# A change to a kernel

A Trainium2 kernel in raw Bass. Each change is traced through the code before it is run; then its result is given, and at the end why.

## The inputs

The reference program's inputs, by name, type and shape:

~~~text
L0_attn_x: float32 [4, 1024, 1024]
L0_attn_Wq: float32 [1024, 1024]
L0_attn_Wk: float32 [256, 1024]
L0_attn_Wv: float32 [256, 1024]
L0_attn_Wo: float32 [1024, 1024]
L0_ffn_in_gamma: float32 [1024]
L0_ffn_in_beta: float32 [1024]
L0_ffn_agg_w: float32 [1024, 1024]
L0_ffn_agg_b: float32 [1024]
L0_ffn_pn_gamma: float32 [1024]
L0_ffn_pn_beta: float32 [1024]
L0_ffn_d1_w: float32 [1024, 4096]
L0_ffn_d1_b: float32 [4096]
L0_ffn_d2_w: float32 [4096, 1024]
L0_ffn_d2_b: float32 [1024]
L0_ffn_bc_w: float32 [1024, 1024]
L0_ffn_bc_b: float32 [1024]
L0_ffn_gate_w: float32 [1024, 1024]
L0_ffn_gate_b: float32 [1024]
L0_ffn_out_gamma: float32 [1024]
L0_ffn_out_beta: float32 [1024]
~~~

## The kernel

This version passes the check below. Parts that the changes do not touch are left out, as marked.

~~~python
from contextlib import ExitStack
import concourse.bass as bass
from concourse import mybir
F32 = mybir.dt.float32
F32R = mybir.dt.float32r
ACT = mybir.ActivationFunctionType
ALU = mybir.AluOpType
AX = mybir.AxisListType
P = 128
B, T, C = 4, 1024, 1024
HEADS, KV, HS = 16, 4, 64
WINDOW, SINK = 512, 4
HID = 4096
KB = C // P
TB = T // P
HB = HID // P
BANK = 512
WB = WINDOW // P
PADDED = P + 4
# ... lines 20 to 27 left out
GROUP = HEADS // KV
UNITS = KV * TB
PT_SLOTS = 6
COLS = 32
# ... lines 32 to 34 left out
def after(n):
    return n + 1
# ... lines 37 to 45 left out
def ln_statistics(dve, ln, n, src, rows, st, mv):
    for half in range(2):
        last = dve.bn_stats(st[0:rows, half, :], src[:, half * BANK:(half + 1) * BANK])
# ... lines 49 to 51 left out
    dve.bn_aggr(mv[0:rows, :], st[0:rows, :, :]).then_inc(ln.var_done, 1)
def ln_rstd(pool, ln, n, mv, rstd, rows, eps, minus_half):
    pool.wait_ge(ln.var_done, n + 1)
    pool.tensor_tensor(rstd[0:rows, 1:2], mv[0:rows, 1:2], eps[0:rows, :], ALU.add).then_inc(ln.eps_added, 1)
# ... lines 56 to 77 left out
def taken_before(u):
    b, s = divmod(u, UNITS)
    whole = sum(taken_of(qb) for qb in range(TB))
    return (KV * b + s // TB) * whole + sum(taken_of(qb) for qb in range(s % TB))
def blocks_before(u):
    b, s = divmod(u, UNITS)
    whole = sum(blocks_of(qb) for qb in range(TB))
    return (KV * b + s // TB) * whole + sum(blocks_of(qb) for qb in range(s % TB))
# ... lines 86 to 93 left out
def unit_with_block(m):
    whole = sum(blocks_of(qb) for qb in range(TB))
    u, left = TB * (m // whole), m % whole
    while left >= blocks_of(u % TB):
# ... lines 98 to 103 stand in the diff
        return ctx.enter_context(nc.sbuf_tensor(name, shape, dt))
    def ps(name, cols):
        return ctx.enter_context(nc.psum_tensor(name, [P, cols], F32))
    def sem(name):
# ... lines 108 to 114 stand in the diff
    q = sb("q", [P, GROUP, T], F32R)
    q_hi, q_lo = q[:, 0:GROUP // 2, :], q[:, GROUP // 2:GROUP, :]
    probs = sb("probs", [P, 2 * GROUP, WIDTH])
    xn = [sb(f"xn{t}", [P, C])[:, :] for t in range(2)]
# ... lines 119 to 127 left out
    fw = [sb(f"fw{s}", [P, 4 * BANK]) for s in range(2)]
    rows = sb("rows", [P, BANK])
    small_rows = sb("small_rows", [P, C + 2 * P])
    thought = small_rows[0:B, 0:C]
    t_rows = small_rows[COLS:COLS + B, 0:C]
    bias_rows = small_rows[64:64 + B, 0:C]
    sink_rows = slice(64, 64 + SINKS)
    low_rows = slice(96, 96 + GROUP * SINK)
    v_raw = small_rows[:, C:C + 2 * P].rearrange("p (m n) -> p m n", m=2)
# ... lines 137 to 140 left out
    affine = sb("affine", [P, 4, KB])
    d1_bias = sb("d1_bias", [P, HB])
    h_pre = sb("h_pre", [P, HB, B])
    cols = sb("cols", [P, HB * B + COLS - B])
    cols_view = cols[:, 0:HB * B].rearrange("p (k b) -> p k b", b=B)
    probs_flat, pt_flat = probs[:, :, :].rearrange("p s n -> p (s n)"), pt[:, :, :, :].rearrange("p s h q -> p (s h q)")
    first_raw = [probs_flat[:, C * i:C * i + C] for i in range(5)]
    first_x = xn + [pt_flat[:, C * i:C * i + C] for i in range(3)]
# ... lines 149 to 155 stand in the diff
    x_loaded = [sem(f"x_loaded{s}") for s in range(2)]
    first_x_loaded = [sem(f"first_x{s}") for s in range(5)]
    first_raw_loaded = [sem(f"first_raw{s}") for s in range(5)]
    raw_loaded = [sem(f"raw_loaded{s}") for s in range(2)]
# ... lines 160 to 165 left out
    gate_high, gate_split, ahead_loaded = sem("gate_high"), sem("gate_split"), sem("ahead_loaded")
# ... lines 167 to 175 left out
    j_full, j_hi, j_taken = sem("j_full"), sem("j_hi"), sem("j_taken")
# ... lines 177 to 179 left out
    turned, pt_ready, pv_done, y_ready = sem("turned"), sem("pt_ready"), sem("pv_done"), sem("y_ready")
# ... lines 181 to 183 left out
    t_rows_ready, cols_scaled, cols_ready = sem("t_rows_ready"), sem("cols_scaled"), sem("cols_ready")
    hid_turned, hid_ready, gelu_done = sem("hid_turned"), sem("hid_ready"), sem("gelu_done")
    folded, biased, thought_ready = sem("folded"), sem("biased"), sem("thought_ready")
# ... lines 187 to 194 left out
    def fw_source(n):
# ... lines 196 to 200 left out
        if t < D1_TILES:
            return d1_view[t // KB, t % KB]
        return pairs_of[1][t - D1_TILES]
    TILES_AT = [{s: [] for s in range(UNITS)} for _ in range(B)]
    for b in range(B - 1):
        for t in range(D1_TILES):
            TILES_AT[b][2 + t].append(t)
        for t, s in enumerate((19, 20, 21, 22, 22, 23, 23, 24, 25, 26, 26, 27, 28, 29, 30, 31)):
            TILES_AT[b][s].append(D1_TILES + t)
    for t, s in enumerate((2, 3, 4, 5, 6, 7, 8, 9, 10, 10, 11, 11, 12, 12, 13, 14, 16, 17, 18, 19, 20, 20, 21, 21,
                           22, 22, 23, 23, 24, 24, 25, 26, 29, 29, 30, 30)):
        TILES_AT[B - 1][s].append(t)
# ... lines 213 to 218 stand in the diff
    STEPS = 3 * KB
    QUERIES = {0: (2, 0, 14), 1: (2, 14, STEPS), 2: (3, 0, 14), 3: (3, 14, STEPS),
               4: (4, 0, STEPS), 5: (5, 0, 14), 6: (5, 14, STEPS),
               8: (6, 0, STEPS), 9: (7, 0, 14), 10: (7, 14, STEPS),
# ... lines 223 to 255 left out
    ORDER = [("w", t, half) for t in FIRST[0:2] for half in range(2)]
# ... lines 257 to 271 left out
    NUMBER = {made: n for n, made in enumerate(ORDER)}
# ... lines 273 to 309 left out
    def sync(sp):
        def fw_load(n):
# ... lines 312 to 316 left out
            dst = fw[n % 2][:, :].rearrange("p (two n) -> p two n", two=2) if two else fw[n % 2][:, :]
            sp.dma_start(dst, fw_source(n)).then_inc(fw_loaded[n % 2], 16)
        def v_weights(slot):
            sp.wait_ge(w_stored[slot], 16 * (KV + 1))
# ... lines 321 to 326 left out
        def store_weights(t):
            slot = weight_slot(t)
            if t in FIRST:
                sp.wait_ge(j_taken, NUMBER["w", t, 1] + 1)
# ... lines 331 to 341 left out
        def wait_made(*made):
            sp.wait_ge(j_full, NUMBER[made] + 1)
        def store_y(u):
            b, s = divmod(u, UNITS)
            g, qb = unit_of(s)
            sp.wait_ge(y_ready, u + 1)
# ... lines 348 to 352 left out
        def load_gate(k):
            if k >= 2:
                sp.wait_ge(gate_split, k - 1)
# ... lines 356 to 358 left out
        def load_ahead():
            wait_made("q", B - 1, 4 * KV - 1)
            sp.wait_ge(xs_stored, 32 * TB * B)
            for t in range(2):
                for part in range(2):
                    sp.dma_start(w[:, t, part * C:part * C + C].bitcast(F32), XS[t, part, :, :]
                                 ).then_inc(ahead_loaded, 16)
# ... lines 366 to 368 left out
        sp.dma_start(thought, x[:, T - 1, :]).then_inc(last_loaded, 16)
        sp.dma_start(bias_rows, agg_b.partition_broadcast(B)).then_inc(bias_loaded, 16)
        for n, vec in enumerate((in_gamma, in_beta, pn_gamma, pn_beta)):
            sp.dma_start(vec_rows[KB * n:KB * n + KB, :], vec.rearrange("(k p) -> k p", p=P)).then_inc(small_loaded, 16)
        sp.dma_start(vec_rows[4 * KB:4 * KB + HB, :], d1_b.rearrange("(k p) -> k p", p=P)).then_inc(small_loaded, 16)
# ... lines 374 to 393 left out
        def store_x(b, t):
            if b:
                sp.wait_ge(x_taken, x_half(b, 2 * t + 1) + 1)
            else:
                sp.wait_ge(j_taken, NUMBER["x", 0, 2 * t + 1] + 1)
# ... lines 399 to 404 left out
        for b in range(B):
            for s in range(UNITS):
# ... lines 407 to 416 left out
                if b == 0:
                    if s == 1:
                        sp.wait_ge(thought_ready, 2)
# ... lines 420 to 426 left out
                if b == B - 1:
                    if s == 26:
                        load_ahead()
                    if s == FOLD_AT:
                        sp.wait_ge(thought_ready, 2 + 2 * B)
# ... lines 432 to 450 left out
        sp.wait_ge(thought_ready, 4 + 2 * B)
        for half in range(2):
            sp.dma_start(BC[:, half, :], t_rows).then_inc(bc_stored, 16)
        store_y(UNITS * B - 2)
    def gpsimd(pool):
# ... lines 456 to 494 left out
        def k_sinks(b, m):
            pool.wait_ge(j_taken, NUMBER["k", b, 2 * m] + 1)
# ... lines 497 to 500 left out
        def v_sinks(b):
            pool.wait_ge(j_taken, NUMBER["v", b, 0] + 1)
# ... lines 503 to 520 left out
        def merge_first(u):
# ... lines 522 to 524 left out
            pool.tensor_tensor(own, own, probs[:, slots, 0:P], ALU.add).then_inc(merged, 2)
# ... lines 526 to 572 left out
    def scalar(act):
# ... lines 574 to 576 left out
        def take_high(kind, b, n):
# ... lines 578 to 580 left out
            if kind == "w":
                if b < K0:
                    act.wait_ge(w_stored[weight_slot(b)], 16)
                dst, src = w[:, weight_slot(b), bass.ts(n, BANK)], bank
            elif kind == "x":
                t, half = divmod(n, 2)
                dst, src = x_hi[:, 4 * half:4 * half + 4, bass.ts(t, P)], bank.rearrange("p (k n) -> p k n", n=P)
            elif kind == "v":
                dst = v_parts(b, n)
                src = bank[:, KV * HS:2 * KV * HS].rearrange("p (m g d) -> p m g d", m=2, g=2)
            elif kind == "k":
                m, ch = divmod(n, 2)
                dst, src = k_hi[:, m, 4 * ch:4 * ch + 4, 0:P], bank.rearrange("p (k n) -> p k n", n=P)
            else:
                dst, src = q_hi[:, n % 2, bass.ts(n // 2 % 2, BANK)], bank
            act.activation(dst, src, ACT.Copy).then_inc(j_hi, 1)
        def turned_high(u, item, half):
            act.wait_ge(x_full, 2 * turned_no(item) + half + 1)
            if item[0] == "w":
                t = item[1]
                act.wait_ge(w_stored[weight_slot(t)], 16 * stores_before(t))
                dst, src = w[:, weight_slot(t), bass.ts(half, BANK)], x_bank(u, half)
            else:
# ... lines 604 to 606 left out
                dst = x_hi[:, 4 * half:4 * half + 4, bass.ts(t, P)]
                src = x_bank(u, half).rearrange("p (k n) -> p k n", n=P)
            act.activation(dst, src, ACT.Copy).then_inc(x_high, 1)
# ... lines 610 to 630 left out
        def step(b, s):
# ... lines 632 to 654 left out
            if b == B - 1:
                for k in GATE_AT.get(s, ()):
                    act.wait_ge(j_full, NUMBER["q", B - 1, 4 * KV - 1] + 1)
                    act.wait_ge(xs_stored, 32 * TB * B)
                    act.wait_ge(raw_gate_loaded[k % 2], 16 * (k // 2) + 16)
                    act.activation(x_hi[:, k, :], xn[k % 2], ACT.Copy).then_inc(gate_high, 1)
# ... lines 661 to 700 left out
    def tensor(pe):
        pe.wait_ge(ident_ready, 1)
        pe.wait_ge(fold_ready, 1)
        def turn_rows(n, blocks=range(KB)):
            if blocks[0] == 0:
                pe.wait_ge(t_rows_ready, n + 1)
                if n > 1:
                    pe.wait_ge(y_ready, UNITS * (n - 1) if n <= B else UNITS * (B - 1) + TURN_AT - 1)
# ... lines 709 to 720 left out
        def fold_rows(n):
            pe.wait_ge(rows_ready, n + 1)
            if 0 < n < 3 * B:
                pe.wait_ge(y_ready, UNITS * (n // 3) - 1)
            if n >= 3 * B:
                pe.wait_ge(y_ready, UNITS * (B - 1) + (FOLD_AT if n == 3 * B else BC_FOLD_AT) - 1)
# ... lines 727 to 729 left out
        def wait_bank(made):
            n = NUMBER[made]
            if n >= EARLY:
                pe.wait_ge(j_taken, n)
            elif n >= len(early_banks):
                pe.wait_ge(j_taken, n - len(early_banks) + 1)
# ... lines 736 to 773 left out
        def wait_x(b, n):
            if b:
                pe.wait_ge(x_taken, x_half(b, n) + 1)
            else:
                pe.wait_ge(j_taken, NUMBER["x", 0, n] + 1)
        def v_proj(b, t):
            wait_bank(("v", b, t))
            wait_x(b, 2 * t + 1)
            if t == 0 and b == 0:
                pe.wait_ge(j_taken, NUMBER["w", V0 + 1, 1] + 1)
            if t == 0 and b:
                for slot in range(2):
                    pe.wait_ge(w_loaded[slot], 16 * (KV + 1) * (b - 1) + 16)
# ... lines 787 to 793 left out
        def proj(kind, b, n, a, z):
            slot, ch = (n % 2, n // 2 % 2) if kind == "q" else (2, n % 2)
            if a == 0:
                wait_bank((kind, b, n))
                wait_x(b, TB * ch + TB - 1)
                t = 2 * (n // 4) + slot if kind == "q" else K0 + n // 2
                if b == 0 and t in FIRST:
                    pe.wait_ge(j_taken, NUMBER["w", t, 1] + 1)
                elif b == 0:
                    pe.wait_ge(x_taken, 2 * LATER_NO[t] + 2)
                elif kind == "q":
                    pe.wait_ge(w_loaded[slot], 16 * (KV + 1) * (b - 1) + 16 * (n // 4) + 32)
# ... lines 806 to 819 left out
        def scores(b, s, pair):
# ... lines 821 to 823 left out
            if u == 0:
                pe.wait_ge(j_taken, EARLY)
            elif s % 4 == 0:
                pe.wait_ge(j_taken, NUMBER["q", b, s // 2 + pair] + 1)
            if s % TB == 0 and g % 2 == 0 and pair == 0:
                pe.wait_ge(j_taken, NUMBER["k", b, g] + 1)
            if s % TB == 4 and g % 2 == 0 and pair == 0:
                pe.wait_ge(j_taken, NUMBER["k", b, g + 1] + 1)
            if s % TB == 1 and g % 2 == 0 and pair == 0:
                pe.wait_ge(k_sink_ready, 2 * b + g // 2 + 1)
            if u or pair:
                pe.wait_ge(masked, GROUP * u + 2 * pair)
            first, width = (qb - n + 1) * PADDED, width_of(qb)
            parts = 1 if width <= BANK else 2
# ... lines 838 to 873 left out
        def values(u):
# ... lines 875 to 877 left out
            if s == 0:
                pe.wait_ge(j_taken, NUMBER["v", b, TB - 1] + 1)
            if u:
                pe.wait_ge(y_ready, u)
# ... lines 882 to 885 left out
            if b == B - 1 and s + 1 == FOLD_AT:
                pe.wait_ge(biased, B)
            if b == B - 1 and s + 1 == TURN_AT:
                pe.wait_ge(cols_ready, 2 + B)
            if b == B - 1 and s + 1 == BC_FOLD_AT:
                pe.wait_ge(thought_ready, 4 + 2 * B)
            if last_step and b + 1 < B:
                pe.wait_ge(biased, b + 1)
# ... lines 894 to 913 left out
        def turn_hidden(b, s, half):
            pe.wait_ge(rows_ready, 1 + 3 * b + half + 1)
            pe.wait_ge(y_ready, UNITS * b + s - 1)
            for i in range(4):
                last = pe.transpose(f_ps[:, bass.ts(i, P)], rows[:, bass.ts(i, P)], ident[:, :])
            last.then_inc(hid_turned, 1)
        def ffn_step(b, s):
            if TILES_AT[b][s]:
                pe.wait_ge(y_ready, UNITS * b + s - 1)
            if s in HIDDEN_AT[b]:
                pe.wait_ge(hid_ready, 2 * b + HIDDEN_AT[b][s] + 1)
            for t in TILES_AT[b][s]:
                n = AGG_TILES + STEP_TILES * b + t
                first, last = t == TILES_AT[b][s][0], t == TILES_AT[b][s][-1]
                if t < D1_TILES:
                    if t == 0:
                        pe.wait_ge(cols_ready, 2 + b)
                    k = t % KB
                    ffn_tile(n, (k, k, k, k), first, last)
                else:
                    if t == D1_TILES:
                        pe.wait_ge(gelu_done, b + 1)
                    if t == STEP_TILES:
# ... lines 937 to 945 stand in the diff
                    turn_probs(u - 1, n)
            def fill(i):
# ... lines 948 to 953 stand in the diff
            if s == 1:
                turn_rows(1 + b, range(KB // 2))
            fill(0)
            if s == 1:
                turn_rows(1 + b, range(KB // 2, KB))
            if b == B - 1 and s == FOLD_AT:
# ... lines 960 to 963 left out
                fold_rows(1 + 3 * B)
            if s in HIDDEN_AT[b]:
                turn_hidden(b, s, HIDDEN_AT[b][s])
            ffn_step(b, s)
# ... lines 968 to 973 stand in the diff
                turn_later(u, turned_in(b, s))
            if u:
                values(u - 1)
            fill(3)
# ... lines 978 to 1000 left out
            square_tile(n, n, AGG_TILES)
            if n + 1 < AGG_TILES:
                proj("q", 0, 1, STEPS // 3 * n, STEPS // 3 * n + STEPS // 3)
# ... lines 1004 to 1009 stand in the diff
    def vector(dve):
        dve.memset(small_rows[:, :], 0.0).then_inc(rows_zeroed, 1)
        dve.wait_ge(ident_ready, 1)
        for ch in range(2):
            last = dve.tensor_reduce(
                fold[:, ch, :], ident[:, :].rearrange("p (k c n) -> p c n k", k=2, c=2)[:, ch, 0:B, :], AX.X, ALU.add)
        last.then_inc(fold_ready, 1)
        dve.tensor_reduce(own_pair[:, :], ident[0:SINKS, 0:SINKS].rearrange("p (c a n) -> p a c n", c=3, a=2),
                          AX.XY, ALU.add).then_inc(own_ready, 1)
        def scale_cols(gamma, n):
            dve.wait_ge(f_turned, n + 1)
            by, shift = (affine[:, m, :].unsqueeze(2).to_broadcast([P, KB, B]) for m in (gamma, gamma + 1))
# ... lines 1022 to 1028 stand in the diff
                out = dst[:, part] if carry is None else rows[COLS * ch:COLS * ch + B, :]
                last = dve.tensor_tensor(out, f_ps[COLS * ch:COLS * ch + B, :], bias_rows[:, part], ALU.add)
                if carry is None:
# ... lines 1032 to 1042 stand in the diff
            else:
                dve.wait_ge(first_x_loaded[t % 5], 16 * (t // 5) + 16)
            if t >= 2:
                dve.wait_ge(shift_ready, TB * b + t - 1)
# ... lines 1047 to 1050 left out
        def take_low(kind, b, n):
            made = (kind, b, n)
            bank = bank_of(made)
            dve.wait_ge(j_hi, NUMBER[made] + 1)
            if kind == "v":
                dst = v_parts(b, n)
                dve.tensor_tensor(dst, bank[:, 0:KV * HS].rearrange("p (m g d) -> p m g d", m=2, g=2), dst,
                                  ALU.add).then_inc(j_taken, 1)
                return
            if kind == "w":
                if b < K0:
                    dve.wait_ge(w_stored[weight_slot(b)], 16)
                dst, hi = w[:, weight_slot(b), C + BANK * n:C + BANK * n + BANK], w[:, weight_slot(b), bass.ts(n, BANK)]
                src = bank
            elif kind == "x":
                t, half = divmod(n, 2)
                at = (slice(None), slice(4 * half, 4 * half + 4), bass.ts(t, P))
                dst, hi, src = x_lo[at], x_hi[at], bank.rearrange("p (k n) -> p k n", n=P)
            elif kind == "k":
                m, ch = divmod(n, 2)
                at = (slice(None), m, slice(4 * ch, 4 * ch + 4), slice(0, P))
                dst, hi, src = k_lo[at], k_hi[at], bank.rearrange("p (k n) -> p k n", n=P)
            else:
                at = (slice(None), n % 2, bass.ts(n // 2 % 2, BANK))
                dst, hi, src = q_lo[at], q_hi[at], bank
            dve.tensor_tensor(dst, src, hi.bitcast(F32), ALU.subtract).then_inc(j_taken, 1)
        def turned_low(u, item, half):
            dve.wait_ge(x_high, 2 * turned_no(item) + half + 1)
            if item[0] == "w":
                t = item[1]
                dve.wait_ge(w_stored[weight_slot(t)], 16 * stores_before(t))
                dst = w[:, weight_slot(t), C + BANK * half:C + BANK * half + BANK]
                src, hi = x_bank(u, half), w[:, weight_slot(t), bass.ts(half, BANK)]
            else:
# ... lines 1085 to 1088 left out
                dst, src, hi = x_lo[at], x_bank(u, half).rearrange("p (k n) -> p k n", n=P), x_hi[at]
            dve.tensor_tensor(dst, src, hi.bitcast(F32), ALU.subtract).then_inc(x_taken, 1)
        def mask_scores(b, s, head):
# ... lines 1092 to 1094 left out
            parts = 1 if width <= BANK else 2
# ... lines 1096 to 1106 left out
        def invert(b, s, pair):
            u = UNITS * b + s
            part = slice(GROUP * (u % 2) + 2 * pair, GROUP * (u % 2) + 2 * pair + 2)
            dve.wait_ge(exp_done, GROUP * u + 2 * pair + 2)
            dve.reciprocal(inv_sum[:, part], row_sum[:, part]).then_inc(inv_ready, 1)
        def merge(b, s, head):
            slot = GROUP * (UNITS * b + s) % (2 * GROUP) + head
            own = probs[:, slot, WB * PADDED:WB * PADDED + P]
            dve.tensor_tensor(own, own, probs[:, slot, 0:P], ALU.add).then_inc(merged, 1)
        def divide(b, s, head):
# ... lines 1117 to 1119 left out
            part = slice(PADDED if is_merged(qb) else 0, width_of(qb))
# ... lines 1121 to 1133 left out
        def take_y(u):
# ... lines 1135 to 1137 left out
            dve.tensor_copy(y[u % 2][:, :], o_ps[:, 0:2 * P]).then_inc(y_ready, 1)
# ... lines 1139 to 1148 left out
        def add_hidden(b, half):
# ... lines 1150 to 1153 left out
            dve.tensor_tensor(h_pre[:, n:n + 16, :].rearrange("p (j i) r -> p j i r", i=4),
# ... lines 1155 to 1157 left out
                              ALU.add).then_inc(hid_ready, 1)
# ... lines 1159 to 1173 left out
        def think(b):
            n = Q_LNS + LNS * b + TB
            dve.wait_ge(thought_ready, 2 + 2 * b)
# ... lines 1177 to 1179 left out
        def apply_thought(b):
            ln_apply(dve, ln, Q_LNS + LNS * b + TB, t_rows, thought, mv[0], rstd[0], B
                     ).then_inc(t_rows_ready, 1)
        def step(b, s):
# ... lines 1184 to 1193 left out
            if s == 0:
                if b < 2:
                    dve.wait_ge(bias_loaded, 16 * b + 16)
                add_rows(b, thought, thought if b else None)
                think(b)
            if s == 1:
# ... lines 1200 to 1208 stand in the diff
                                ).then_inc(cols_ready, 1)
            if b == B - 1 and s == BC_FOLD_AT:
                dve.wait_ge(bias_loaded, 48)
                add_rows(1 + B, t_rows, None)
            if s in HIDDEN_AT[b]:
                add_hidden(b, HIDDEN_AT[b][s])
            if TILES_AT[b][s]:
# ... lines 1216 to 1221 stand in the diff
            take_place(1)
            if u and has_sink((u - 1) % TB):
                take_sinks(u - 1)
            divide_pair(b, s, 1)
# ... lines 1226 to 1236 left out
        def first_thought(n):
            ln_statistics(dve, ln, FIRST_LNS[n], thought, B, st[n], mv[n])
        def apply_first(n, dst, done):
            ln_apply(dve, ln, FIRST_LNS[n], dst, thought, mv[n], rstd[n], B).then_inc(done, 1)
# ... lines 1241 to 1271 left out
        dve.tensor_copy(d1_bias[:, :], f_ps[:, 4 * KB:4 * KB + HB]).then_inc(vec_ready, 1)
# ... lines 1273 to 1284 left out
        k = KB - 1
        dve.wait_ge(gate_high, KB)
        dve.wait_ge(xs_stored, 32 * TB * B)
        dve.tensor_tensor(x_lo[:, k, :], xn[k % 2], x_hi[:, k, :].bitcast(F32), ALU.subtract).then_inc(gate_split, 1)
        take_sinks(UNITS * B - 1)
        take_y(UNITS * B - 1)
    def first_over(eng):
        eng.wait_ge(pv_done, UNITS * B)
        eng.wait_ge(y_ready, UNITS * B)
        eng.wait_ge(pt_ready, taken_before(UNITS * B))
        eng.wait_ge(pt_split, 2 * packed_before(UNITS * B))
        eng.wait_ge(gate_split, KB)
        eng.wait_ge(bc_stored, 32)
        eng.wait_ge(ahead_loaded, 64)
    def gate_ready(pe):
        pe.wait_ge(gate_high, KB)
# ... lines 1301 to 1306 stand in the diff
    def sb(name, shape, dt=F32):
        return ctx.enter_context(nc.sbuf_tensor(name, shape, dt))
    def ps(name):
        return ctx.enter_context(nc.psum_tensor(name, [P, C], F32))
# ... lines 1311 to 1317 stand in the diff
    yt = [sb(f"b_y{s}", [P, C]) for s in range(2)]
    (x_hi, x_lo), (y_hi, y_lo) = [[operands[:, n, part * C:part * C + C].rearrange("p (k n) -> p k n", n=P)
                                   for n in range(2)] for part in range(2)], [
        operands[:, 2, part * C:part * C + C].rearrange("p (k n) -> p k n", n=P) for part in range(2)]
    a, res = sb("b_a", [P, C]), sb("b_res", [P, C])
    eps_x, eps_ffn, minus_half = sb("b_eps_x", [P, 1]), sb("b_eps_ffn", [P, 1]), sb("b_minus_half", [P, 1])
# ... lines 1324 to 1331 stand in the diff
    RAW = len(raw)
    raw_loaded = [sem(f"b_raw_loaded{s}") for s in range(RAW)]
    vec_loaded = sem("b_vec_loaded")
    bc_loaded = sem("b_bc_loaded")
    x_loaded = [sem(f"b_x_loaded{s}") for s in range(2)]
    y_loaded = [sem(f"b_y_loaded{s}") for s in range(2)]
    xs_loaded = [sem(f"b_xs_loaded{s}") for s in range(2)]
# ... lines 1339 to 1344 left out
    gate_done, out_done = sem("b_gate_done"), sem("b_out_done")
    z_ready, sig_ready, mixed, added = sem("b_z"), sem("b_sig"), sem("b_mixed"), sem("b_added")
    normed, scaled, shifted, sig2_ready = sem("b_normed"), sem("b_scaled"), sem("b_shifted"), sem("b_sig2")
    silu_done, gated, res_ready = sem("b_silu"), sem("b_gated"), sem("b_res_ready")
    def post_no(t):
        return 2 * t + 2 if follows(t, 1) else 2 * TILES - 1
# ... lines 1351 to 1359 left out
    GROUP = TB // 2
# ... lines 1361 to 1372 left out
    def follows(t, n):
        return not isinstance(t, int) or t + n < TILES
    def sync(sp):
        def load_split(t, s):
            for part, xs in enumerate((x_hi, x_lo)):
                sp.dma_start(xs[s][:, :, :].rearrange("p k n -> p (k n)").bitcast(F32),
                             xs_rows[bass.ds(2 * P * t + P * part, P), :]).then_inc(xs_loaded[s], 16)
        start_counted(sp, stored, *xs_loaded, *xs_loaded, dma=True)
        first_over(sp)
        for n in range(O_TILES):
# ... lines 1383 to 1393 left out
            if n == RAW - 1:
                for k in range(2):
                    sp.wait_ge(y_stored[k], 16 * B * KV * TB)
# ... lines 1397 to 1400 left out
        for dst, vec in ((gamma, out_gamma), (beta, out_beta)):
            sp.dma_start(dst[:, :], vec.partition_broadcast(P)).then_inc(vec_loaded, 16)
        sp.wait_ge(w_lo_ready, O_TILES)
        sp.dma_start(yt[1][:, :], y_rows[bass.ts(1, P), :]).then_inc(y_loaded[1], 16)
        def load_bc(group):
            if not isinstance(group, int) or group:
                sp.wait_ge(mixed, after(GROUP * group))
            sp.dma_start(bc[:, :], bc_rows[bass.ds(group, 1), :].rearrange("a c -> (a c)")
                         .partition_broadcast(P)).then_inc(bc_loaded, 16)
        def body(t, s, pair, group):
            if follows(t, 2):
                sp.wait_ge(gate_done, t + 1)
                load_split(t + 2, s)
                sp.wait_ge(y_lo_ready, after(t + 1))
                sp.dma_start(yt[s][:, :], y_rows[bass.ds(P * (t + 2), P), :]).then_inc(y_loaded[s], 16)
            sp.wait_ge(res_ready, after(t + 1))
# ... lines 1417 to 1419 left out
        def last_two():
            sp.wait_ge(res_ready, after(Z))
            sp.dma_start(out_flat[bass.ts(Z - 1, P), :], res[:, :]).then_inc(stored, 16)
            for half in range(2):
                sp.wait_ge(res_ready, after(Z + 1 + half))
                part = bass.ts(half, BANK)
                sp.dma_start(out_flat[bass.ts(Z, P), part], z_res[:, part]).then_inc(stored, 16)
# ... lines 1427 to 1440 left out
    def scalar(act):
# ... lines 1442 to 1444 left out
        def hi_part(dst, src, ready):
            act.activation(dst[:, :, :].rearrange("p k n -> p (k n)"), src[:, :], ACT.Copy).then_inc(ready, 1)
        act.wait_ge(y_loaded[0], 16)
        hi_part(y_hi, yt[0], y_hi_ready)
        def body(t, s, pair, group):
            act.wait_ge(z_ready, after(t + 1))
# ... lines 1451 to 1454 left out
            if follows(t, 1):
                act.wait_ge(y_loaded[1 - s], 16 * (pair + (s == 1)) + 16)
                act.wait_ge(out_done, t + 1)
                hi_part(y_hi, yt[1 - s], y_hi_ready)
        def last_two():
            act.wait_ge(z_ready, after(Z))
            act.activation(a[:, :], a[:, :], ACT.Sigmoid).then_inc(sig_ready, 1)
            act.wait_ge(y_loaded[1], 16 * (TILES // 2))
            act.wait_ge(gate_done, Z)
# ... lines 1464 to 1467 left out
            act.wait_ge(z_ready, after(Z + 1))
# ... lines 1469 to 1472 left out
    def tensor(pe):
        def products(out_, hi, lo, w_hi, w_lo, blocks=range(KB), halves=(0, 1)):
            for c in blocks:
                for lhs, rhs in ((hi, w_hi), (hi, w_lo), (lo, w_hi)):
                    for half in halves:
                        last = pe.matmul(out_[:, bass.ts(half, BANK)], lhs[:, c, :], rhs(c, half),
                                         start=(c == 0 and lhs is hi and rhs is w_hi),
                                         stop=(c == KB - 1 and lhs is lo))
            return last
        def gate_part(part):
            return lambda c, half: part[:, c, bass.ts(half, BANK)]
# ... lines 1484 to 1513 stand in the diff
            pe.wait_ge(y_lo_ready, after(Z + 1))
            for half in range(2):
                products(z_ps, z_hi, z_lo, parts[2], parts[3], halves=(half,)).then_inc(out_done, 1)
        tiles(pe, body, None, last_two)
    def vector(dve):
        start_counted(dve, res_ready, gated, y_lo_ready, mixed, z_ready)
# ... lines 1520 to 1528 left out
        def lo_part(dst, src, hi, hi_ready, n, ready):
            dve.wait_ge(hi_ready, n)
            dve.tensor_tensor(dst[:, :, :].rearrange("p k n -> p (k n)"), src[:, :],
                              hi[:, :, :].rearrange("p k n -> p (k n)").bitcast(F32),
# ... lines 1533 to 1535 left out
        def body(t, s, pair, group):
            dve.wait_ge(res_ready, after(t))
            dve.wait_ge(gate_done, t + 1)
            dve.tensor_tensor(a[:, :], gate_ps[s][:, :], gate_bias[:, :], ALU.add).then_inc(z_ready, 1)
            n = post_no(t)
            if follows(t, 1):
                dve.wait_ge(x_loaded[1 - s], 16 * (pair + (s == 1)) + 16)
# ... lines 1543 to 1549 left out
            dve.wait_ge(mixed, after(t + 1))
            dve.tensor_tensor(a[:, :], a[:, :], xn[s][:, :], ALU.add).then_inc(added, 1)
# ... lines 1552 to 1557 left out
            dve.tensor_tensor(a[:, :], a[:, :], beta[:, :], ALU.add).then_inc(shifted, 1)
# ... lines 1559 to 1562 left out
            dve.tensor_tensor(a[:, :], out_ps[:, :], a[:, :], ALU.mult).then_inc(gated, 1)
            if follows(t, 1):
                lo_part(y_lo, yt[1 - s], y_hi, y_hi_ready, t + 2, y_lo_ready)
            dve.wait_ge(gated, after(t + 1))
            dve.tensor_tensor(res[:, :], a[:, :], xt[s][:, :], ALU.add).then_inc(res_ready, 1)
        def last_two():
            t = Z - 1
            dve.wait_ge(res_ready, after(t))
            dve.wait_ge(gate_done, t + 1)
            dve.tensor_tensor(a[:, :], gate_ps[0][:, :], gate_bias[:, :], ALU.add).then_inc(z_ready, 1)
# ... lines 1573 to 1577 left out
            dve.wait_ge(mixed, after(t + 1))
            dve.tensor_tensor(a[:, :], a[:, :], xn[0][:, :], ALU.add).then_inc(added, 1)
# ... lines 1580 to 1586 left out
            dve.tensor_tensor(a[:, :], a[:, :], beta[:, :], ALU.add).then_inc(shifted, 1)
            dve.wait_ge(gate_done, Z + 1)
            dve.wait_ge(y_lo_ready, after(Z))
            dve.tensor_tensor(z_a[:, :], gate_ps[1][:, :], gate_bias[:, :], ALU.add).then_inc(z_ready, 1)
# ... lines 1591 to 1595 left out
            dve.wait_ge(mixed, after(Z + 1))
            dve.wait_ge(xn_ready, Z + 1)
            dve.tensor_tensor(z_a[:, :], z_a[:, :], xn[1][:, :], ALU.add).then_inc(added, 1)
# ... lines 1599 to 1603 left out
            dve.tensor_tensor(a[:, :], out_ps[:, :], a[:, :], ALU.mult).then_inc(gated, 1)
# ... lines 1605 to 1608 left out
            dve.tensor_tensor(z_a[:, :], z_a[:, :], beta[:, :], ALU.add).then_inc(shifted, 1)
            dve.wait_ge(gated, after(t + 1))
            dve.tensor_tensor(res[:, :], a[:, :], xt[0][:, :], ALU.add).then_inc(res_ready, 1)
            dve.wait_ge(sig2_ready, Z + 1)
            dve.tensor_tensor(z_a[:, :], z_a[:, :], z_res[:, :], ALU.mult).then_inc(silu_done, 1)
            for half in range(2):
                part = bass.ts(half, BANK)
                dve.wait_ge(silu_done, Z + 1)
                dve.wait_ge(out_done, Z + 1 + half)
                dve.tensor_tensor(z_a[:, part], z_ps[:, part], z_a[:, part], ALU.mult).then_inc(gated, 1)
                dve.wait_ge(gated, after(Z + 1 + half))
                dve.tensor_tensor(z_res[:, part], z_a[:, part], xt[1][:, part], ALU.add).then_inc(res_ready, 1)
        tiles(dve, body, None, last_two)
    return sync, gpsimd, scalar, tensor, vector
def program(nc, x, Wq, Wk, Wv, Wo, in_gamma, in_beta, agg_w, agg_b, pn_gamma, pn_beta, d1_w, d1_b, d2_w, d2_b,
            bc_w, bc_b, gate_w, gate_b, out_gamma, out_beta, out):
    WT = nc.dram_tensor("WT", (O0, P, 2 * C), F32, kind="Internal").ap()
    Y = nc.dram_tensor("Y", (B * TB, P, KB, P), F32, kind="Internal").ap()
    BC = nc.dram_tensor("BC", (B, 2, C), F32, kind="Internal").ap()
    XS = nc.dram_tensor("XS", (B * TB, 2, P, KB * P), F32, kind="Internal").ap()
    with ExitStack() as ctx:
        shared = [ctx.enter_context(nc.sbuf_tensor(name, shape, F32R))
# ... lines 1631 to 1636 stand in the diff
                nc, first_memory, ctx, shared, y_stored, WT, Y, BC, XS, x, gate_w, Wq, Wk, Wv, in_gamma, in_beta,
                agg_w, agg_b, pn_gamma, pn_beta, d1_w, d1_b, d2_w, d2_b, bc_w, bc_b)
        last = finish(nc, ctx, ctx, shared, first_over, gate_ready, y_stored, Wo, Y, BC, XS, x, gate_b, out_gamma,
                      out_beta, out)
# ... lines 1641 to 1666 left out
def kernel(**inputs):
# ... lines 1668 to 1673 left out
    for name in _INS:
        a = _np.ascontiguousarray(inputs[name])
        arrays[f"in_{name}_dram"] = a
        args.append(nc.dram_tensor(f"in_{name}_dram", a.shape, _mybir.dt.from_np(a.dtype), kind="ExternalInput").ap())
    for i, (shape, dtype) in enumerate(_OUTS):
        dt = _mybir.dt.from_np(_np.dtype(dtype))
        args.append(nc.dram_tensor(f"out_{i}_dram", shape, dt, kind="ExternalOutput").ap())
# ... lines 1681 to 1684 left out
~~~

## The check

Each version is built for the chip and then run in the instruction-level simulator with its race detector on. The run must end, and the outputs must be finite and agree with the reference within bounds. A version can fail by a data race, a semaphore race, a deadlock, NaN or inf, wrong values, a read of memory that it has not written, or a refusal by the build. The simulator fills memory that was never written with NaN and refuses most reads of bytes that still belong to an earlier tile. The race detector takes semaphore waits and drains, with what follows from them, as order. Queue order serves between TensorE's matmuls and transposes, except in the row-tile case below; on another engine it does not order a compute instruction's write after an earlier compute instruction's read, whatever the distance. It also counts as data races, when nothing orders them, two engines on one PSUM bank and 32-partition quadrant, reads included; two matmuls from different row tiles of one tiling mode into one bank and quadrant; and two Pool instructions in which different Q7 cores both read or both write the same 16 partitions, the cores being counted from each operand's start partition. A wait on an engine's compute instruction covers its earlier compute instructions. Most reads of SBUF or PSUM bytes last written under another tensor's name are refused, padding included.

## Change 1, to the kernel above

~~~diff
--- before.py
+++ after.py
@@ -98,6 +98,7 @@
         left -= blocks_of(u % TB)
         u += 1
     return u
+FIRST_GATE = 6
 def attend(nc, ctx, sems, shared, y_stored, WT, Y, BC, XS, x, gate_w, Wq, Wk, Wv, in_gamma, in_beta, agg_w, agg_b, pn_gamma, pn_beta, d1_w, d1_b, d2_w, d2_b,
            bc_w, bc_b):
     def sb(name, shape, dt=F32):
@@ -108,7 +109,7 @@
         return sems.enter_context(nc.semaphore(name))
     WIDTH = WIDE + SINK
     SINKS = 3 * GROUP * SINK
-    x_hi, x_lo, w, ident, y = shared
+    x_hi, x_lo, w, ident, y, first_gate_ps = shared
     k_hi = sb("k_hi", [P, K_TILES, TB, PADDED], F32R)
     k_lo = sb("k_lo", [P, K_TILES, TB, PADDED], F32R)
     v = sb("v", [P, 3, TB, 2, HS])
@@ -149,7 +150,7 @@
     vec_rows = y[0][0:4 * KB + HB, 0:P]
     s_ps = [ps(f"s_ps{n}", 2 * BANK) for n in range(2)]
     t_ps = [ps(f"t_ps{n}", BANK) for n in range(2)]
-    o_ps, j_ps = ps("o_ps", BANK), ps("j_ps", BANK)
+    o_ps, j_ps = (first_gate_ps[:, bass.ts(n, BANK)] for n in range(2))
     f_ps = o_ps
     f_cols = f_ps[:, :].rearrange("p (k n) -> p k n", n=64)[:, :, COLS:COLS + B]
     small_loaded, bias_loaded, last_loaded = sem("small_loaded"), sem("bias_loaded"), sem("last_loaded")
@@ -213,6 +214,7 @@
     HIDDEN_AT = [{2 + KB: 0, 2 + D1_TILES: 1}] * (B - 1) + [{2 + KB: 0, D1_TILES - 1: 1}]
     FOLD_AT, TURN_AT, BC_FOLD_AT = 27, 28, 31
     GATE_AT = {26: (0,), 27: (1, 2), 28: (3, 4), 29: (5,), 30: (6,), 31: (7,)}
+    FIRST_GATE_AT, LAST_GATE_AT, END_GATE = {28: (0,), 29: (1,), 30: (2,), 31: (4,)}, {30: (3,)}, (5,)
     LOAD_GATE_AT = {24: (0, 1), 27: (2,), 28: (3, 4), 29: (5,), 30: (6, 7)}
     def sums_before(b, s):
         return sum(1 for n in range(UNITS * b + s) if TILES_AT[n // UNITS][n % UNITS])
@@ -937,9 +939,20 @@
                         pe.wait_ge(cols_ready, 2 + B)
                     k = (t - D1_TILES) % D2_TILES
                     ffn_tile(n, (2 * k, 2 * k, 2 * k + 1, 2 * k + 1), first, last)
+        def gate_half(c):
+            if c == 0:
+                pe.wait_ge(ahead_loaded, 64)
+                pe.wait_ge(j_taken, NUMBER["q", B - 1, 4 * KV - 1] + 1)
+            pe.wait_ge(gate_high, c + 1)
+            pe.wait_ge(gate_split, c + 1)
+            hi, lo = [w[:, 0, C * part + P * c:C * part + P * c + P] for part in range(2)]
+            half = bass.ts(1, BANK)
+            for lhs, rhs in ((hi, x_hi), (hi, x_lo), (lo, x_hi)):
+                pe.matmul(j_ps[:, :], lhs, rhs[:, c, half], start=(c == 0 and lhs is hi and rhs is x_hi), stop=False)
         def step(b, s):
             u = UNITS * b + s
             turns = turns_of((u - 1) % TB) if u else 0
+            last_batch = b == B - 1
             found = places(b, s)
             def turn_two(i):
                 for n in range(i, min(i + 2, turns)):
@@ -948,6 +961,8 @@
                 if found[i]:
                     make(*found[i])
             scores(b, s, 0)
+            for c in FIRST_GATE_AT.get(s, ()) if last_batch else ():
+                gate_half(c)
             turn_two(0)
             if s == 0:
                 fold_rows(3 * b)
@@ -968,6 +983,8 @@
             scores(b, s, 1)
             turn_two(2)
             fill(1)
+            for c in LAST_GATE_AT.get(s, ()) if last_batch else ():
+                gate_half(c)
             turn_two(4)
             fill(2)
             if turned_in(b, s):
@@ -1004,6 +1021,8 @@
         for b in range(B):
             for s in range(UNITS):
                 step(b, s)
+        for c in END_GATE:
+            gate_half(c)
         for i in range(turns_of(TB - 1)):
             turn_probs(UNITS * B - 1, i)
         values(UNITS * B - 1)
@@ -1022,7 +1041,7 @@
             dve.tensor_tensor(cols_view[:, 0:KB, :], f_cols, by, ALU.mult).then_inc(cols_scaled, 1)
             dve.wait_ge(cols_scaled, n + 1)
             dve.tensor_tensor(cols_view[:, 0:KB, :], cols_view[:, 0:KB, :], shift, ALU.add).then_inc(cols_ready, 1)
-        def add_rows(n, dst, carry):
+        def add_rows(n, dst, carry, carry_on=True):
             dve.wait_ge(folded, n + 1)
             for ch in range(2):
                 part = bass.ts(ch, BANK)
@@ -1032,11 +1051,14 @@
                     last.then_inc(thought_ready, 1)
             if carry is not None:
                 last.then_inc(biased, 1)
-                dve.wait_ge(biased, n)
-                for ch in range(2):
-                    part = bass.ts(ch, BANK)
-                    dve.tensor_tensor(dst[:, part], carry[:, part], rows[COLS * ch:COLS * ch + B, :],
-                                      ALU.add).then_inc(thought_ready, 1)
+                if carry_on:
+                    add_carry(n, dst, carry)
+        def add_carry(n, dst, carry):
+            dve.wait_ge(biased, n)
+            for ch in range(2):
+                part = bass.ts(ch, BANK)
+                dve.tensor_tensor(dst[:, part], carry[:, part], rows[COLS * ch:COLS * ch + B, :],
+                                  ALU.add).then_inc(thought_ready, 1)
         def stats(b, t):
             if b:
                 dve.wait_ge(x_loaded[t % 2], 16 * (4 * (b - 1) + t // 2) + 16)
@@ -1200,9 +1222,7 @@
                 scale_cols(2, 1 + b)
             take_place(0)
             if b == B - 1 and s == FOLD_AT:
-                add_rows(B, thought, thought)
-                dve.wait_ge(thought_ready, 2 + 2 * B)
-                dve.tensor_copy(t_rows, thought).then_inc(t_rows_ready, 1)
+                add_rows(B, thought, thought, carry_on=False)
             if b == B - 1 and s == TURN_AT:
                 dve.wait_ge(f_turned, 2 + B)
                 dve.tensor_copy(cols_view[:, 0:KB, :], f_cols
@@ -1216,6 +1236,10 @@
                 add_sums(b, s)
             mask_scores(b, s, 2)
             mask_scores(b, s, 3)
+            if b == B - 1 and s == FOLD_AT:
+                add_carry(B, thought, thought)
+                dve.wait_ge(thought_ready, 2 + 2 * B)
+                dve.tensor_copy(t_rows, thought).then_inc(t_rows_ready, 1)
             if ahead is not None:
                 stats(b + 1, ahead)
             divide_pair(b, s, 0)
@@ -1301,6 +1325,7 @@
         pe.wait_ge(gate_split, KB)
         pe.wait_ge(ahead_loaded, 64)
         pe.wait_ge(masked, GROUP * UNITS * B)
+        pe.wait_ge(y_ready, UNITS * B)
     return (sync, gpsimd, scalar, tensor, vector), first_over, gate_ready
 def finish(nc, ctx, sems, shared, first_over, gate_ready, y_stored, Wo, Y, BC, XS, x, gate_b, out_gamma, out_beta, out):
     TILES = B * TB
@@ -1311,7 +1336,7 @@
     def sem(name):
         return sems.enter_context(nc.semaphore(name))
     wo = sb("wo", [P, O_TILES, 2, KB, P], F32R)
-    g_hi, g_lo, operands, ident, y = shared
+    g_hi, g_lo, operands, ident, y, gate_0 = shared
     gate_bias, gamma, beta, bc = (sb(n, [P, C]) for n in ("gate_bias", "gamma", "beta", "bc"))
     xt = [sb(f"b_x{s}", [P, C]) for s in range(2)]
     xn = [sb(f"b_xn{s}", [P, C]) for s in range(2)]
@@ -1324,8 +1349,8 @@
     st = [sb(f"b_st{s}", [P, 2, 6]) for s in range(2)]
     mv = [sb(f"b_mv{s}", [P, 2]) for s in range(2)]
     rstd = [sb(f"b_rstd{s}", [P, 2]) for s in range(2)]
-    gate_ps = [ps(f"gate_ps{n}") for n in range(2)]
-    out_ps, turn_ps = ps("out_ps"), ps("turn_ps")
+    gate_1, out_ps, turn_ps = ps("gate_ps1"), ps("out_ps"), ps("turn_ps")
+    gate_ps = [gate_0, gate_1]
     Z = TILES - 1
     z_a, z_res, z_hi, z_lo, z_ps = yt[0], xn[0], x_hi[0], x_lo[0], gate_ps[0]
     raw = [yt[1], a, res, xn[1], gamma, beta]
@@ -1484,30 +1509,33 @@
         def wo_part(part):
             return lambda c, half: wo[:, 4 * half:4 * half + 4, part, c, :]
         parts = [gate_part(g_hi), gate_part(g_lo), wo_part(0), wo_part(1)]
-        def gate(t, s, blocks=range(KB)):
-            return products(gate_ps[s], x_hi[s], x_lo[s], parts[0], parts[1], blocks)
+        def gate(s, blocks=range(KB), halves=(0, 1)):
+            return products(gate_ps[s], x_hi[s], x_lo[s], parts[0], parts[1], blocks, halves)
         gate_ready(pe)
-        first_blocks = {0: range(4), 2: range(4, 6), 4: range(6, 7), 6: range(7, KB)}
+        gate(1, range(KB // 2))
         for n in range(O_TILES):
-            if n in first_blocks:
-                last = gate(0, 0, first_blocks[n])
-            if n == 6:
-                last.then_inc(gate_done, 1)
             pe.wait_ge(raw_loaded[n % RAW], 16 * (n // RAW) + 16)
             if n >= 2:
                 pe.wait_ge(w_lo_ready, n - 1)
             for c in range(KB):
                 last = pe.transpose(wo_ps(n)[:, bass.ts(c, P)], raw[n % RAW][:, bass.ts(c, P)], ident[:, :])
             last.then_inc(wo_turned, 1)
+            if 1 <= n <= 4:
+                gate(0, range(2 * n - 2, 2 * n), (0,))
+            elif n == 5:
+                gate(0, range(FIRST_GATE, KB), (1,)).then_inc(gate_done, 1)
+            elif n == 6:
+                gate(1, range(KB // 2, KB // 2 + 1))
+        gate(1, range(KB // 2 + 1, KB)).then_inc(gate_done, 1)
         def body(t, s, pair, group):
-            if follows(t, 1):
-                pe.wait_ge(z_ready, after(t))
-                pe.wait_ge(xs_loaded[1 - s], 32 * (pair + (s == 1)) + 32)
-                gate(t + 1, 1 - s).then_inc(gate_done, 1)
             pe.wait_ge(w_lo_ready, O_TILES)
             pe.wait_ge(gated, after(t))
             pe.wait_ge(y_lo_ready, after(t + 1))
             products(out_ps, y_hi, y_lo, parts[2], parts[3]).then_inc(out_done, 1)
+            if follows(t, 2):
+                pe.wait_ge(z_ready, after(t + 1))
+                pe.wait_ge(xs_loaded[s], 32 * pair + 64)
+                gate(s).then_inc(gate_done, 1)
         def last_two():
             body(Z - 1, 0, Z // 2, None)
             pe.wait_ge(z_ready, after(Z))
@@ -1631,6 +1659,7 @@
                   for name, shape in (("x_hi", [P, KB, T]), ("x_lo", [P, KB, T]), ("w", [P, 3, 2 * C]))]
         shared.append(ctx.enter_context(nc.sbuf_tensor("ident", [P, P], F32)))
         shared.append([ctx.enter_context(nc.sbuf_tensor(f"y{n}", [P, 2 * P], F32)) for n in range(2)])
+        shared.append(ctx.enter_context(nc.psum_tensor("o_j_gate_ps", [P, 2 * BANK], F32)))
         y_stored = [ctx.enter_context(nc.semaphore(f"y_stored{n}")) for n in range(2)]
         with ExitStack() as first_memory:
             first, first_over, gate_ready = attend(
~~~

### Trace

1. The diff, hunk by hunk.
- `FIRST_GATE = 6`, a module constant.
- `shared` gains a sixth entry, `first_gate_ps`; `o_ps, j_ps` become its two 512-column slices instead of two tensors.
- `FIRST_GATE_AT`, `LAST_GATE_AT` and `END_GATE` place blocks 0 to 5.
- New `gate_half(c)`, called after `scores(b, s, 0)`, after `fill(1)` and after the step loop; it writes `j_ps` and reads `w` slot 0, `x_hi` and `x_lo`.
- `add_rows` splits off `add_carry`; at `FOLD_AT` the carry and the `t_rows` copy move behind `mask_scores(b, s, 3)`.
- `gate_ready` gains `y_ready >= UNITS * B`.
- `finish`: `gate_0` comes from `shared`; `gate_1`, `out_ps`, `turn_ps` are allocated. The gate is reordered: tiles 0 and 1 before the loop, tile t+2 at the end of `body`.
- `program` allocates `o_j_gate_ps`, [P, 2*BANK].

2. PSUM space. `o_j_gate_ps` takes 4096 bytes, two banks. `attend` adds two `s_ps` of two banks and two `t_ps` of one, total 8. `finish` adds three [P, C] tensors of two banks, 6 + 2 = 8. Both fit. Each slice is one whole bank, so a `start` on `o_ps` cannot clear bits of `j_ps`: the Trainium skill's PSUM page confines the cleared region to the 2 KiB bank that holds the output.

3. Slices as APs. `o_ps[:, 0:2 * P]`, `f_ps[:, :].rearrange(...)` and `f_ps[COLS * ch:COLS * ch + B, :]` all index an AP again, which is legal. The generator yields exactly two items.

4. Accumulation coverage of tile 0. Half 1: step 28 block 0, step 29 block 1, step 30 block 2 and, after `fill(1)`, block 3, step 31 block 4, then block 5. In `finish`, n == 5 gives `range(6, 8)` with half 1. That is 0 to 7 once each, `start` only on block 0, which is issued first. Half 0: n = 1..4 gives 0-1, 2-3, 4-5, 6-7, with `start` at block 0. The products are (hi, x_hi), (hi, x_lo), (lo, x_hi), as in `products`. The operand `w[:, 0, C * part + P * c : ... + P]` is the same byte range as `operands[:, 0, part * C ...]` viewed `p (k n)`, so sums agree.

5. Could another user of the `j_ps` bank collide with the open group? Projections use it; `gate_half(0)` waits `j_taken >= NUMBER["q", B - 1, 4 * KV - 1] + 1`. The increment is the DVE read, which itself waited `j_hi` from the ACT read. `load_ahead` treats this same q item as the last reader of `w` and `x_hi`. The body of `bank_of` and the definition of `x_bank` are left out; the printed folding, hidden and value work uses `f_ps = o_ps`, which is the other bank. No printed line touches `j_ps` after that point.

6. Operands of `gate_half`. `w` slot 0 comes from `load_ahead`: 2 tiles times 2 parts times 16 = 64, and `pe.wait_ge(ahead_loaded, 64)` takes the full count. `x_hi[:, k, :]` is ordered by `gate_high >= c + 1`, and ACT writes k in order. `x_lo` is ordered by `gate_split >= c + 1`. Can a late split satisfy the count early? `load_gate(k)` waits `gate_split >= k - 1`, so the load for k = 7 follows six increments, and k = 7 cannot stand in for any of 0 to 5. All names are `w`, `x_hi`, `x_lo`, unchanged.

7. Does PE stall in a cycle there? At step 28, c = 0 needs ACT's step-26 copy. At 29, c = 1 is a step-27 copy. At 30, c = 2 (27) and c = 3 (28). At 31, c = 4 (28); at the end, c = 5 (29). The loads for k = 2 (step 27) already require split 0, and k = 5 (step 29) requires split 3, so each split has to come by the step that precedes its PE use. For c = 4, load 6 at step 30 needs split 4. PE has issued `scores(b, s, 0)` before each wait, so DVE and ACT can finish the previous step. The exact line for splits 0 to 6 is left out.

8. The moved carry at s = 27. Are `rows` overwritten between `add_rows` and `add_carry`? Candidates are `add_hidden` (`HIDDEN_AT[B - 1]` holds only steps 10 and `D1_TILES - 1`, 15 with 16 tiles) and `add_sums` (run only if `TILES_AT[B - 1][27]`). The schedule list jumps 25, 26, 29, so 27 is empty. `rows` stays. `add_carry` waits `biased >= B`, and the next `thought_ready >= 2 + 2 * B` wait covers its reads and writes before the copy.

9. Deadlock through the delay? `values` for s = 26 waits `biased >= B`, still incremented before the masks. The masks need `scores(b, 27, 1)`, issued before that `values`; PE before it runs `fold_rows(3 * B)`, which needs nothing from the carry. Sync waits `thought_ready >= 2 + 2 * B` at 27 and only resumes a little later; the DVE masks do not need its later loads on any printed line.

10. Handover to `finish`. `gate(1, range(4))` writes `gate_1`, in the bytes of `s_ps0`; `masked >= GROUP * UNITS * B` orders the DVE readers, as it did for the earlier tensor there. `out_ps` and `turn_ps` now lie over `s_ps1` and the `t_ps` pair; the transposes wait `raw_loaded`, whose DMAs follow `first_over(sp)` with `pt_ready`, `pt_split` and `y_ready`. Which tensor `wo_ps` returns is left out. Half 0 of `gate_0` is the old `o_ps`: the new `y_ready >= UNITS * B` orders it after the last `take_y`, whose DVE position also covers the earlier `f_ps` reads. Both halves are written under `o_j_gate_ps`, so the read keeps one name.

11. `gate_done` counts. n == 5 raises it to 1; half 0 was issued earlier on TensorE, where MATMULs complete in program order. After the loop `gate(1, 5..7)` raises it to 2, blocks 0 to 4 having gone earlier. Body t raises it to t + 3. DVE for tile t waits t + 1: right tile every time.

12. Body waits. `z_ready >= after(t + 1)` = t + 2; DVE seeds 1, so that is the read of `gate_ps[s]` for tile t. `xs_loaded[s] >= 32 * pair + 64`: the seed is 32 per slot, t = 0 needs 64 for tile 2, t = 29 (pair 14) needs 512 = 16 tiles times 32. Sync's `load_split(t + 2, s)` waits `gate_done >= t + 1`, already reachable. t = 30 is an integer and `follows(30, 2)` is false, so no 33rd gate appears.

13. The last pair. `z_ps = gate_ps[0]` is written after `z_ready >= after(Z)`, that is after DVE reads tile 30. `z_hi` overwrites slot 0 after `gate_done >= Z` = 31, which is tile 30's gate. Tile 31 uses `gate_1` and was issued in body 29. No cycle: `out_done` for t precedes the gate wait in each body.

14. Weighing. No printed line gives a fault. The riskiest new access is the group held open in the `j_ps` bank from step 28 into `finish`; the `j_taken` wait on the last q item closes its start, and the new `y_ready` wait closes the neighbouring bank. Residual risk lies in the omitted split placement and `wo_ps`. The forecast is a pass.

Verdict before the run: it passes the check (chance of passing: 80 in 100).

### Result

The version passed the check.

## Why change 1 passed

A near version read memory that it had not written, or went out of bounds:

~~~text
RuntimeError: Attempt to read data for psum tensor gate_ps0 (id: 10) accessed memory that's potentially conflicting with
  - j_ps (line 107, 
~~~

From that version to this one:

~~~diff
--- before.py
+++ after.py
@@ -110,5 +110,5 @@
     WIDTH = WIDE + SINK
     SINKS = 3 * GROUP * SINK
-    x_hi, x_lo, w, ident, y = shared
+    x_hi, x_lo, w, ident, y, first_gate_ps = shared
     k_hi = sb("k_hi", [P, K_TILES, TB, PADDED], F32R)
     k_lo = sb("k_lo", [P, K_TILES, TB, PADDED], F32R)
@@ -151,5 +151,5 @@
     s_ps = [ps(f"s_ps{n}", 2 * BANK) for n in range(2)]
     t_ps = [ps(f"t_ps{n}", BANK) for n in range(2)]
-    o_ps, j_ps = ps("o_ps", BANK), ps("j_ps", BANK)
+    o_ps, j_ps = (first_gate_ps[:, bass.ts(n, BANK)] for n in range(2))
     f_ps = o_ps
     f_cols = f_ps[:, :].rearrange("p (k n) -> p k n", n=64)[:, :, COLS:COLS + B]
@@ -1337,5 +1337,5 @@
         return sems.enter_context(nc.semaphore(name))
     wo = sb("wo", [P, O_TILES, 2, KB, P], F32R)
-    g_hi, g_lo, operands, ident, y = shared
+    g_hi, g_lo, operands, ident, y, gate_0 = shared
     gate_bias, gamma, beta, bc = (sb(n, [P, C]) for n in ("gate_bias", "gamma", "beta", "bc"))
     xt = [sb(f"b_x{s}", [P, C]) for s in range(2)]
@@ -1350,5 +1350,5 @@
     mv = [sb(f"b_mv{s}", [P, 2]) for s in range(2)]
     rstd = [sb(f"b_rstd{s}", [P, 2]) for s in range(2)]
-    gate_1, out_ps, turn_ps, gate_0 = ps("gate_ps1"), ps("out_ps"), ps("turn_ps"), ps("gate_ps0")
+    gate_1, out_ps, turn_ps = ps("gate_ps1"), ps("out_ps"), ps("turn_ps")
     gate_ps = [gate_0, gate_1]
     Z = TILES - 1
@@ -1660,4 +1660,5 @@
         shared.append(ctx.enter_context(nc.sbuf_tensor("ident", [P, P], F32)))
         shared.append([ctx.enter_context(nc.sbuf_tensor(f"y{n}", [P, 2 * P], F32)) for n in range(2)])
+        shared.append(ctx.enter_context(nc.psum_tensor("o_j_gate_ps", [P, 2 * BANK], F32)))
         y_stored = [ctx.enter_context(nc.semaphore(f"y_stored{n}")) for n in range(2)]
         with ExitStack() as first_memory:
~~~

Tile 0's half-1 gate group opens in the bank of `j_ps` at step 28. It takes blocks 0 to 5 in `gate_half` and blocks 6 and 7 in `finish`, from `gate(0, range(FIRST_GATE, KB), (1,))`. The easiest place to break is the name of those bytes, because the read `gate_ps[s]` comes in `finish`.

The rule comes from the check: most reads of bytes last written under another tensor's name are refused. The line that meets it is `shared.append(ctx.enter_context(nc.psum_tensor("o_j_gate_ps", [P, 2 * BANK], F32)))`. `o_ps` and `j_ps` are slices of that tensor, and `gate_0` is the whole of it.

The near version kept `ps("o_ps", BANK), ps("j_ps", BANK)` in the first part and allocated `ps("gate_ps0")` last in `finish`, which put it over those banks. Its message names a read of `gate_ps0` that conflicts with `j_ps`; the reading instruction is likely the accumulating matmul or the VectorE add of `gate_bias`.

Two further waits guard the two banks. `gate_half` waits for `NUMBER["q", B - 1, 4 * KV - 1] + 1` on `j_taken` before the `start` matmul. `gate_ready` waits for `y_ready` at `UNITS * B` before half 0 goes into the old `o_ps` bank.

The trace in hindsight. The forecast was right. Step 10 decided it: both halves are "written under `o_j_gate_ps`", the point on which the near version failed. Step 4's block coverage, step 5's `j_taken` wait and step 6's operand waits close the open group's other risks. Step 5 is wrong in one detail: `load_ahead` loads only `w`, so its wait on the last q item says nothing of `x_hi`; the wait before `x_hi` is overwritten is ScalarE's own, on `j_full`, in its `GATE_AT` loop. The conclusion is not affected.

Step 5 left `bank_of` and `x_bank` open, step 7 the lines for splits 0 to 6, and step 10 `wo_ps`. The pass settles these for the checker's schedule: no conflict, race or deadlock appeared there. A run of this version on a chip is not run.

To carry over. When a PSUM accumulation group opens in one part of a kernel and ends in a later part, check that every write and the final read go through one tensor, not through two tensors that the allocator places on the same bank. Check also that the bank's last reader is awaited before the group's `start`.
